# A change to a kernel

A Trainium2 kernel in raw Bass. Each change is traced through the code before it is run; then its result is given, and at the end why.

## The inputs

The reference program's inputs, by name, type and shape:

~~~text
x: float32 [4, 1024, 256]
ctx_768: float32 [4, 77, 192]
mask_BxS2_bf1: bool [4, 77]
L0_xattn_Wq: float32 [256, 256]
L0_xattn_bq: float32 [256]
L0_xattn_Wk: float32 [192, 256]
L0_xattn_bk: float32 [256]
L0_xattn_Wv: float32 [192, 256]
L0_xattn_bv: float32 [256]
L0_xattn_Wo: float32 [256, 256]
L0_xattn_bo: float32 [256]
L0_ffn_w_gate: float32 [768, 256]
L0_ffn_w_up: float32 [768, 256]
L0_ffn_w_down: float32 [256, 768]
L1_xattn_g_norm: float32 [256]
L1_xattn_null_kv: float32 [2, 64]
L1_xattn_Wq: float32 [256, 1024]
L1_xattn_Wkv: float32 [192, 2048]
L1_xattn_Wout: float32 [1024, 256]
L1_xattn_g_out: float32 [256]
L1_ffn_W: float32 [8, 256, 256]
L1_ffn_b: float32 [8, 256]
L1_ffn_Wg: float32 [8, 256]
L1_ffn_bg: float32 [8]
~~~

## The kernel

This version passes the check below. Parts that the changes do not touch are left out, as marked.

~~~python
from contextlib import ExitStack
import concourse.bass as bass
from concourse import mybir
from concourse.alu_op_type import AluOpType as ALU
F32 = mybir.dt.float32
F32R = mybir.dt.float32r
I16 = mybir.dt.int16
U16 = mybir.dt.uint16
U8 = mybir.dt.uint8
ACT = mybir.ActivationFunctionType
AX = mybir.AxisListType
RMAX = bass.bass_isa.ReduceOp.max
P = 128
B, SEQ, D = 4, 1024, 256
NKEY, CD = 77, 192
H = 16
NT = B * SEQ // P
TPB = SEQ // P
KT = D // P
CK = CD // 96
CP = CD // CK
KP = 80
QW = 4 * KP
SW = H * KP
NJ = SW // P
# ... lines 26 to 35 left out
class At:
    def __init__(self, t0, i=None):
        self.t0, self.i = t0, i
    def __add__(self, k):
        return At(self.t0 + k, self.i)
    def of(self, f):
        if self.i is None:
            return f(self.t0)
        return self.i * (f(self.t0 + 2) - f(self.t0)) + f(self.t0)
# ... lines 45 to 48 left out
    def batch(self):
# ... lines 50 to 53 left out
    def ok(self):
        return 0 <= self.t0 < NT
# ... lines 56 to 63 left out
class Slots:
    def __init__(self, order):
        self.order = order
        self.at = {x: n for n, x in enumerate(order)}
    def bank(self, kind, t, k=0):
        return self.at[kind, t.t0, k] % 2
    def before(self, kind, t, k=0):
# ... lines 71 to 73 left out
        kd, tt, kk = self.order[n - 2]
        return kd, t + (tt - t.t0), kk
# ... lines 76 to 94 left out
def _program(nc, stack, x, ctx_kv, mask, w, out, upto):
# ... lines 96 to 98 left out
    xs = sbuf(stack, "xs", [P, NT * D])
    ident = sbuf(stack, "ident", [P, P])
    mhalf = sbuf(stack, "mhalf", [P, 1])
    hstat = sbuf(stack, "hstat", [P, NT * 2])
    hrstd = sbuf(stack, "hrstd", [P, NT])
    hamax = sbuf(stack, "hamax", [P, NT])
    psel = sbuf(stack, "psel", [P, 2, HJ, 3])
    ctxT = sbuf(stack, "ctxT", [CP, CK, B, KP])
    def xt(t):
        return xs[:, bass.ds(t.n * D, D)] if t.i is not None else xs[:, t.t0 * D:(t.t0 + 1) * D]
    def col(a, t, n=1):
        return a[:, bass.ds(t.n * n, n)] if t.i is not None else a[:, t.t0 * n:t.t0 * n + n]
# ... lines 111 to 128 left out
    with ExitStack() as st:
# ... lines 130 to 138 left out
        with nc.Block() as block:
# ... lines 140 to 158 left out
            def _(pool):
                pool.memset(ident[:], 0.0).then_inc(s_id, 1)
# ... lines 161 to 164 left out
                pool.affine_select(out=ident[:], in_=ident[:], compare_op=ALU.not_equal, fill=1.0, base=0,
# ... lines 166 to 185 left out
            def _(pe):
                pe.wait_ge(s_ctx, 80)
                pe.wait_ge(s_id, 5)
                for k in range(CK):
                    for b in range(B):
                        last = pe.transpose(pb[k][0:CP, b * KP:b * KP + NKEY], ctx[:, b, k * CP:(k + 1) * CP],
                                            ident[0:NKEY, 0:NKEY])
# ... lines 193 to 199 left out
                for n, (b, j) in enumerate((b, j) for b in range(B) for j in range(NJ)):
# ... lines 201 to 211 left out
            def _(dve):
# ... lines 213 to 232 left out
                for n, (b, j) in enumerate((b, j) for b in range(B) for j in range(NJ)):
# ... lines 234 to 247 left out
    attention(nc, stack, sem, sbuf, xt, col, 0, dict(
        s_x=s_x, ident=ident, mhalf=mhalf, wq=wq0, bq=bq0, wo=wo0, bo=bo0, keys=keys0, vals=vals0,
# ... lines 250 to 252 left out
    if upto >= 2:
        ffn(nc, sem, old, sbuf, xs, dict(w, ident=ident, mhalf=mhalf, hstat=hstat, hrstd=hrstd, hamax=hamax))
    if upto >= 3:
        old, sem = sem, Sems(nc)
        with ExitStack() as att1:
            p1 = prepare1(nc, att1, sem, old, sbuf, dict(w, ident=ident, ctxT=ctxT, psel=psel, mask=mask))
            attention(nc, stack, sem, sbuf, xt, col, 1, dict(p1, ident=ident, mhalf=mhalf))
    if upto >= 4:
        return moe(nc, stack, sem, sbuf, xs, xt, col, dict(w, ident=ident, mhalf=mhalf), out)
    finish(nc, stack, xs, out, sem)
def prepare1(nc, st, sem, retired, sbuf, c):
    OD = H * D1
# ... lines 265 to 270 left out
    keysh = sbuf(st, "keysh", [P, B, KT, SW], F32R)
    keysl = sbuf(st, "keysl", [P, B, KT, SW], F32R)
# ... lines 273 to 276 left out
    with ExitStack() as tp:
# ... lines 278 to 297 left out
        with nc.Block() as block:
# ... lines 299 to 315 left out
            def _(pool):
                pool.memset(mb[:], 0.0).then_inc(s_id3, 1)
                for r in range(3):
                    last = pool.tensor_copy(id3[:, r, :], c["ident"][0:NKEY, 0:KP])
# ... lines 320 to 325 left out
            def _(pe):
                pe.wait_ge(s_in, 64)
                for m in range(NM // 2):
                    if m >= 2:
                        pe.wait_ge(s_wTe, m - 1)
                    for n in range(2):
                        for k in range(KT):
                            last = pe.transpose(WT[m % 2][:, (2 * n + k) * P:(2 * n + k + 1) * P],
                                                wq[:, k, (2 * m + n) * P:(2 * m + n + 1) * P], c["ident"][:])
# ... lines 335 to 376 left out
            def _(act):
                act.wait_ge(s_m, 96)
                act.mul(gsc[:], gsc[:], D1 ** -0.5).then_inc(s_Ah, 1)
                for m in range(NM // 2):
                    act.wait_ge(s_wT, m + 1)
                    act.copy(wqT[:, 2 * m:2 * m + 2, :].rearrange("p m n -> p (m n)"), WT[m % 2][:]).then_inc(s_wTe, 1)
                for n in range(4 * NM):
# ... lines 384 to 387 left out
                    act.activation(keysh[:, :, k, h * KP:(h + 1) * KP],
# ... lines 389 to 391 left out
            def _(dve):
# ... lines 393 to 398 left out
                dve.tensor_tensor(nsel[:], c["psel"][:, 1], c["psel"][:, 0], ALU.subtract).then_inc(s_nv, 1)
# ... lines 400 to 412 left out
                def remainder(n):
                    m, hh, k = n // 4, n // 2 % 2, n % 2
                    h = 2 * m + hh
                    dve.wait_ge(s_Ah, n + 2)
                    hi = keysh[:, :, k, h * KP:(h + 1) * KP]
                    dve.scalar_tensor_tensor(keysl[:, :, k, h * KP:(h + 1) * KP],
                                             AB[n % 2][:, 0:B * KP].rearrange("p (b k) -> p b k", b=B),
                                             gsc[:, k:k + 1], hi.bitcast(F32), ALU.mult,
                                             ALU.subtract).then_inc(s_Al, 1)
                for m in range(NM):
# ... lines 423 to 442 left out
                    for n in range(4 * m, 4 * m + 4):
                        remainder(n)
    retired.stack.close()
    return dict(keysh=keysh, keysl=keysl, vals=vals, wo=wo, gout=gout)
# ... lines 447 to 456 left out
def attention(nc, stack, sem, sbuf, xt, col, layer, c):
    L1 = layer == 1
    dh = D1 if L1 else D0
    OD = H * dh
    NO = OD // P
    PH = 1 if L1 else 2
    NC = NO // 4 if L1 else 1
    sb = [0, 1, 2, 0] if L1 else [0, 1, 2, 3]
    PTS = [range(0, 4), range(4, 8), range(8, 10)]
# ... lines 466 to 468 left out
    s_stat, s_aggr, s_veps, s_rstd, s_xn = s("stat"), s("aggr"), s("veps"), s("rstd"), s("xn")
    s_xT, s_xTe, s_q, s_qe, s_S = s("xT"), s("xTe"), s("q"), s("qe"), s("S")
    s_mx, s_clip, s_U, s_sh, s_P = s("mx"), s("clip"), s("U"), s("sh"), s("P")
    s_PT, s_PTe, s_PV, s_rec, s_O = s("PT"), s("PTe"), s("PV"), s("rec"), s("O")
    s_oT, s_oTe, s_y, s_xb, s_x1 = s("oT"), s("oTe"), s("y"), s("xb"), s("x1")
# ... lines 474 to 490 stand in the diff
            S, R, PV, M = ps[0:3], ps[3:5], ps[5:7], ps[7]
        else:
            S, R, PV, M = ps[0:4], ps[4:6], ps[6:7], ps[7]
        stats = sbuf(st, tag + "stats", [P, 2, 6])
        xag = sbuf(st, tag + "xag", [P, 2, 2])
        xve = sbuf(st, tag + "xve", [P, 2])
        xrs = sbuf(st, tag + "xrs", [P, 2])
        xn = [sbuf(st, f"{tag}xn{i}", [P, D]) for i in range(2)]
        xnT = [sbuf(st, f"{tag}xnT{i}", [P, KT, P], F32R if L1 else F32) for i in range(2)]
        xnl = [sbuf(st, f"{tag}xnl{i}", [P, KT, P], F32R) for i in range(2)] if L1 else None
        qT = None if L1 else [sbuf(st, f"{tag}qT{i}", [P, KT, P]) for i in range(2)]
        mx = [sbuf(st, f"{tag}mx{i}", [P, H]) for i in range(2)]
        U = [sbuf(st, f"{tag}U{i}", [P, SW]) for i in range(2)]
        PTs = [sbuf(st, f"{tag}PT{i}", [P, NJ, P]) for i in range(2)]
        rc = [sbuf(st, f"{tag}rc{i}", [P, H]) for i in range(2)]
        o = [sbuf(st, f"{tag}o{i}", [P, OD]) for i in range(2)]
        oT = [sbuf(st, f"{tag}oT{i}", [P, NO, P]) for i in range(2)]
        st2 = sbuf(st, tag + "st2", [P, 2, 6])
        yag = sbuf(st, tag + "yag", [P, 2, 2])
        hb = None if L1 else sbuf(st, tag + "hb", [P, 2, D])
        if L1:
            yb = [sbuf(st, f"{tag}yb{i}", [P, D]) for i in range(2)]
            yve = sbuf(st, tag + "yve", [P, 2])
            yrs = sbuf(st, tag + "yrs", [P, 2])
        def ring_wait(pe, kind, t, k=0):
            prev = ring.before(kind, t, k)
            if prev is not None:
                pe.wait_ge(*freed[prev[0]](prev[1], prev[2]))
            return R[ring.bank(kind, t, k)]
# ... lines 520 to 575 stand in the diff
                            r = ring_wait(pe, "PT", t, k)
                            for n, j in enumerate(js):
                                last = pe.transpose(r[:, n * P:(n + 1) * P], U[t.p][:, j * P:(j + 1) * P],
# ... lines 579 to 588 stand in the diff
                            for k in range(KT):
                                last = pe.matmul(M[:, m * P:(m + 1) * P], c["wq"][:, k, m * P:(m + 1) * P],
                                                 xnT[a.p][:, k, :], start=(k == 0), stop=(k == KT - 1))
                        last.then_inc(s_q, 1)
                    a = t + -1
                    if a.ok():
# ... lines 595 to 602 stand in the diff
                            y = M
                        for k in range(NO):
                            last = pe.matmul(y[:, 0:D], oT[a.p][:, k, :], c["wo"][:, k, :],
                                             start=(k == 0), stop=(k == NO - 1))
                        last.then_inc(s_y, 1)
                    if t.ok():
                        if t.t0 >= 1:
                            pe.wait_ge(s_O, t.of(lambda n: n))
                        for k, js in enumerate(PTS):
                            pe.wait_ge(s_PTe, t.of(lambda n: 3 * n + k + 1))
                            for j in js:
                                h0, nh = tile_heads(j)
                                h0 += 8 * (j // HJ)
                                if L1:
                                    row = t.batch * (NJ * (3 * D1 + 3)) + j * (3 * D1 + 3)
                                    vals = c["vals"][:].rearrange("p b j e -> p (b j e)")
                                    hl = h0 % 8
                                    pe.matmul(PV[j // HJ][:, hl * D1:(hl + nh) * D1], PTs[t.p][:, j, :],
                                              vals[:, bass.ds(row, nh * D1)], start=(j % HJ == 0),
                                              stop=(j % HJ == HJ - 1), skip_group_check=True)
                                    last = pe.matmul(M[:, h0:h0 + nh], PTs[t.p][:, j, :],
                                                     vals[:, bass.ds(row + 3 * D1, nh)], start=(j == 0),
                                                     stop=(j == NJ - 1), skip_group_check=True)
                                    continue
                                E = D0 + 1
                                last = pe.matmul(
                                    PV[0][:, h0 * E:(h0 + nh) * E], PTs[t.p][:, j, :],
                                    c["vals"][:].rearrange("p b j h e -> p (b j h e)")[
                                        :, bass.ds(t.batch * (NJ * 3 * E) + j * 3 * E, nh * E)],
                                    start=(j == 0), stop=(j == NJ - 1), skip_group_check=True)
                        last.then_inc(s_PV, 1)
                pipeline(pe, body, FIRST, LAST, LO, HI)
# ... lines 635 to 641 stand in the diff
                            act.wait_ge(s_S, a.of(lambda n: 4 * (n - 1)))
                        elif a.t0 >= 2:
                            act.wait_ge(s_q, a.of(lambda n: n - 1))
                        act.copy(xnT[a.p][:].rearrange("p k n -> p (k n)"),
                                 R[ring.bank("xT", a)][:, 0:D]).then_inc(s_xTe, 1)
                    a = t + -1
                    if a.ok():
                        if a.t0 >= 2:
                            act.wait_ge(s_y, a.of(lambda n: n - 1))
                        for kk in range(NC):
                            act.wait_ge(s_oT, a.of(lambda n: NC * n + kk + 1))
# ... lines 653 to 672 stand in the diff
                            act.wait_ge(s_S, a.of(lambda n: 4 * (n - 1)))
                        for m in range(KT):
# ... lines 675 to 681 stand in the diff
                            act.activation(U[a.p][:], U[a.p][:], ACT.Exp).then_inc(s_P, 1)
                        else:
                            act.wait_ge(s_sh, a.of(lambda n: 2 * n + 2))
                            act.activation(U[a.p][:, 0:2 * QW], U[a.p][:, 0:2 * QW], ACT.Exp).then_inc(s_P, 1)
                            act.wait_ge(s_mx, a.of(lambda n: 4 * n + 4))
                            for h in range(8, H):
                                v = U[a.p][:, h * KP:(h + 1) * KP]
                                last = act.activation(v, v, ACT.Exp, bias=mx[a.p][:, h:h + 1])
                            last.then_inc(s_P, 1)
                pipeline(act, body, FIRST, LAST, LO, HI)
            @block.gpsimd
            def _(pool):
                def rsqrt(t, ve, rs, s_ve, s_rs):
                    pool.wait_ge(s_ve, t.of(lambda n: n + 1))
# ... lines 696 to 709 stand in the diff
                        pool.wait_ge(s_xn, t.of(lambda n: n + 1))
                        pool.tensor_tensor(xt(t), xt(t), c["bo"][:], ALU.add).then_inc(s_xb, 1)
                    a = t + -1
                    if a.ok() and L1:
                        rsqrt(a, yve, yrs, s_ve2, s_rs2)
                    a = t + -2
                    if a.ok() and L1:
                        pool.wait_ge(s_h, a.of(lambda n: n + 1))
                        pool.tensor_tensor(yb[a.p][:], yb[a.p][:], c["gout"][:], ALU.mult).then_inc(s_yg, 1)
                        pool.wait_ge(s_yg, a.of(lambda n: n + 1))
                        pool.tensor_tensor(xt(a), xt(a), yb[a.p][:], ALU.add).then_inc(s_x1, 1)
# ... lines 721 to 728 stand in the diff
                        def quad(g):
                            return S[sb[g]][:, 0:QW].rearrange("p (h k) -> p h k", k=KP)
                        def top(g):
                            dve.wait_ge(s_S, a.of(lambda n: 4 * n + g + 1))
                            dve.tensor_reduce(mx[a.p][:, 4 * g:4 * g + 4], quad(g), AX.X, ALU.max).then_inc(s_mx, 1)
                        def shift(g):
                            dve.wait_ge(s_mx, a.of(lambda n: 4 * n + g + 1))
                            dve.tensor_tensor(U[a.p][:, g * QW:(g + 1) * QW].rearrange("p (h k) -> p h k", k=KP),
                                              quad(g), mx[a.p][:, 4 * g:4 * g + 4].unsqueeze(2).broadcast_to([P, 4, KP]),
                                              ALU.subtract).then_inc(s_U, 1)
                        top(0)
                        top(1)
# ... lines 741 to 748 stand in the diff
                            dve.wait_ge(s_PT, a.of(lambda n: 3 * (n - 1)))
                        def clip(g):
                            dve.wait_ge(s_S, a.of(lambda n: 4 * n + g + 1))
                            dve.tensor_scalar(U[a.p][:, g * QW:(g + 1) * QW], S[g][:, 0:QW], CLAMP, -CLAMP, ALU.min,
                                              ALU.max).then_inc(s_clip, 1)
                        def neg_top(g):
                            dve.wait_ge(s_clip, a.of(lambda n: 4 * n + g + 1))
                            dve.tensor_reduce(mx[a.p][:, 4 * g:4 * g + 4],
                                              U[a.p][:, g * QW:(g + 1) * QW].rearrange("p (h k) -> p h k", k=KP),
# ... lines 758 to 762 left out
                        neg_top(1)
                        clip(3)
                        neg_top(2)
                        neg_top(3)
                    a = t + -1
                    if a.ok() and not L1:
# ... lines 769 to 775 stand in the diff
                            dve.wait_ge(s_xT, b.of(lambda n: n - 1))
                        if a.ok() and not L1:
# ... lines 778 to 791 stand in the diff
                            if not b.ok():
                                dve.wait_ge(s_x1, a.of(lambda n: n + 1))
                            dve.bn_stats(st2[:, a.p, :], xt(a)).then_inc(s_st2, 1)
# ... lines 795 to 801 stand in the diff
                    if a.ok() and L1:
                        dve.wait_ge(s_rs2, a.of(lambda n: n + 1))
                        dve.tensor_scalar(yb[a.p][:], yb[a.p][:], yag[:, a.p, 0:1], yrs[:, a.p:a.p + 1],
                                          ALU.subtract, ALU.mult).then_inc(s_h, 1)
# ... lines 806 to 813 stand in the diff
                        dve.wait_ge(s_rec, t.of(lambda n: n + 1))
                        if t.t0 >= 2:
                            dve.wait_ge(s_oT, t.of(lambda n: NC * (n - 1)))
                        statistics_done()
                        for g in range(2):
                            last = dve.tensor_tensor(
# ... lines 820 to 822 left out
                        last.then_inc(s_O, 1)
                    if t.ok() and not L1:
                        dve.wait_ge(s_PV, t.of(lambda n: n + 1))
# ... lines 826 to 828 left out
                        if t.t0 >= 2:
                            dve.wait_ge(s_oT, t.of(lambda n: n - 1))
                        statistics_done()
                        dve.tensor_tensor(o[t.p][:].rearrange("p (h d) -> p h d", d=D0), pv[:, :, 0:D0],
                                          rc[t.p][:].unsqueeze(2).broadcast_to([P, H, D0]),
                                          ALU.mult).then_inc(s_O, 1)
                    if (t + -1).ok():
# ... lines 836 to 845 stand in the diff
                        dve.tensor_scalar(yve[:, a.p:a.p + 1], yag[:, a.p, 1:2], EPS, None, ALU.add).then_inc(s_ve2, 1)
                    elif a.ok():
                        dve.wait_ge(s_ag2, a.of(lambda n: n + 1))
                        dve.tensor_scalar(hb[:, a.p, :], xt(a), yag[:, a.p, 0:1], None, ALU.subtract).then_inc(s_h, 1)
                        dve.tensor_copy(col(c["hstat"], a, 2), yag[:, a.p, :])
# ... lines 851 to 857 stand in the diff
                            dve.tensor_scalar(xve[:, a.p:a.p + 1], xag[:, a.p, 1:2], 1.0 + EPS, EPS * EPS, ALU.mult,
                                              ALU.add).then_inc(s_veps, 1)
                        else:
                            dve.tensor_scalar(xve[:, a.p:a.p + 1], xag[:, a.p, 1:2], EPS, None,
                                              ALU.add).then_inc(s_veps, 1)
                if not L1:
                    for b in range(B):
                        dve.wait_ge(c["s_x"][b], 16)
                pipeline(dve, body, FIRST, LAST, LO, HI)
def ffn(nc, sem, retired, sbuf, xs, c):
# ... lines 868 to 887 left out
    with ExitStack() as st:
# ... lines 889 to 900 left out
        ps = [st.enter_context(nc.psum_tensor(f"f_ps{i}", [P, 512], F32)) for i in range(8)]
        T, R, Y = ps[0:2], ps[2:6], ps[6:8]
        (sh, ih, sup, kup, sga, kga, ssl, ksl, spr, kpr, tmp, sps) = [sc[:, i:i + 1] for i in range(12)]
        with ExitStack() as sw:
# ... lines 905 to 920 left out
            def bank(n):
                return R[n % 4][:].rearrange("p (k n) -> p k n", k=2)
            hstat = c["hstat"][:].rearrange("p (t c) -> p t c", c=2)
            with nc.Block() as block:
                @block.gpsimd
                def _(pool):
                    pool.wait_ge(s_ln, 1)
                    pool.tensor_tensor(c["hrstd"][:], c["hrstd"][:], c["mhalf"][:].broadcast_to([P, NT]),
                                       ALU.pow).then_inc(s_ln, 1)
                @block.sync
                def _(sp):
                    for i, n in enumerate(("L0_ffn_w_up", "L0_ffn_w_gate", "L0_ffn_w_down")):
# ... lines 933 to 937 left out
                def _(dve):
# ... lines 939 to 956 left out
                    for n in range(9):
                        dve.wait_ge(s_wh, n + 1)
                        dve.tensor_tensor(split(n, False), bank(n), split(n, True).bitcast(F32),
                                          ALU.subtract).then_inc(s_wl, 1)
# ... lines 961 to 963 left out
                def _(pe):
                    for n in range(9):
# ... lines 966 to 968 left out
                        for j, src in enumerate(blocks(n)):
                            last = pe.transpose(R[n % 4][:, j * P:(j + 1) * P], src, c["ident"][:])
                        last.then_inc(s_wT, 1)
                @block.scalar
                def _(act):
                    for n in range(9):
                        act.wait_ge(s_wT, n + 1)
                        act.copy(split(n, True), bank(n)).then_inc(s_wh, 1)
# ... lines 977 to 995 left out
        def unit(n):
            return G[:, bass.ds(n * UW, UW)]
        with nc.Block() as block:
            @block.vector
            def _(dve):
# ... lines 1001 to 1007 left out
                def body(t):
                    a = t + 2
                    if 0 <= a.t0 < NCH:
                        if a.t0 >= 1:
                            dve.wait_ge(s_hT, a.of(lambda n: n))
                        for j in range(TC):
                            n = a.n * TC + j
                            last = dve.tensor_scalar(hb[:, j, :], xs[:, bass.ds(n * D, D)],
                                                     c["hstat"][:, bass.ds(n * 2, 1)],
                                                     c["hrstd"][:, bass.ds(n, 1)], ALU.subtract, ALU.mult)
# ... lines 1018 to 1021 left out
                    if 0 <= a.t0 < NCH:
# ... lines 1023 to 1025 left out
                        for k in range(KT):
                            dve.tensor_tensor(hl[a.p][:, k, :], T[k][:], hh[a.p][:, k, :].bitcast(F32),
                                              ALU.subtract).then_inc(s_hl, 1)
                    if 0 <= t.t0 < NCH:
                        for m in range(NM):
                            dve.wait_ge(s_ev, t.of(lambda n: NM * n + m + 1))
                            src = ub[:, m, :] if m < MF else G[:, bass.ds((t.n * MF + m - MF) * CW, CW)]
                            dve.tensor_reduce(amt[:, bass.ds((t.n * NM + m), 1)], src, AX.X, ALU.max,
# ... lines 1034 to 1039 left out
                for g, (scale, factor) in enumerate(((sup, kup), (sga, kga))):
# ... lines 1041 to 1058 left out
            def _(pe):
                def body(t):
                    a = t + 1
                    if 0 <= a.t0 < NCH:
# ... lines 1063 to 1065 left out
                        for k in range(KT):
                            for j in range(TC):
                                last = pe.transpose(T[k][:, j * P:(j + 1) * P], hb[:, j, k * P:(k + 1) * P],
                                                    c["ident"][:])
                        last.then_inc(s_hT, 1)
                    if 0 <= t.t0 < NCH:
                        pe.wait_ge(s_hh, t.of(lambda n: 2 * n + 2))
                        pe.wait_ge(s_hl, t.of(lambda n: 2 * n + 2))
                        for m in range(NM):
# ... lines 1075 to 1079 left out
                            for w_, h_ in pairs:
                                for k in range(KT):
                                    last = pe.matmul(R[m % 4][:], w_[:, g, k, mm * P:(mm + 1) * P], h_[t.p][:, k, :],
# ... lines 1083 to 1087 left out
            def _(act):
                def body(t):
                    a = t + 2
                    if 0 <= a.t0 < NCH:
                        act.wait_ge(s_hq, a.of(lambda n: n + 1))
                        act.copy(hb[:], hq[:]).then_inc(s_hf, 1)
                    a = t + 1
                    if 0 <= a.t0 < NCH:
# ... lines 1096 to 1098 left out
                        for k in range(KT):
                            act.copy(hh[a.p][:, k, :], T[k][:]).then_inc(s_hh, 1)
                    if 0 <= t.t0 < NCH:
                        for m in range(NM):
# ... lines 1103 to 1106 left out
                            dst = ub[:, m, :] if m < MF else G[:, bass.ds((t.n * MF + m - MF) * CW, CW)]
                            act.copy(dst, R[m % 4][:]).then_inc(s_ev, 1)
                pipeline(act, body, -2, NCH - 1, 2, 5)
            @block.sync
            def _(sp):
                with sp.Fori(0, NCH) as i:
                    sp.wait_ge(s_ev, i * NM + MF)
                    sp.dma_start(uscr[bass.ds(i * UC, UC)].rearrange("u p n -> p u n"),
# ... lines 1115 to 1117 left out
        with nc.Block() as block:
# ... lines 1119 to 1136 left out
            def _(sp):
                def load(t):
                    if t.t0 >= 2:
                        sp.wait_ge(s_uq, t.of(lambda n: n - 1))
                    sp.dma_start(ul[t.p][:], uscr[bass.ds(t.n, 1)].rearrange("u p n -> p (u n)")
# ... lines 1142 to 1149 left out
            def _(dve):
                def silu(t):
# ... lines 1152 to 1157 left out
                    dve.tensor_reduce(am2[:, bass.ds(t.n, 1)], unit(t.n), AX.X, ALU.max,
# ... lines 1159 to 1170 left out
                def product(t):
# ... lines 1172 to 1175 left out
                    dve.tensor_reduce(am3[:, bass.ds(t.n, 1)], unit(t.n), AX.X, ALU.max,
# ... lines 1177 to 1190 left out
        with nc.Block() as block:
            @block.vector
            def _(dve):
                def body(t):
                    a = t + 1
                    if 0 <= a.t0 < NCH:
                        for k in range(UC):
# ... lines 1198 to 1201 left out
                            dve.tensor_tensor(ol[a.p][:, k, :], oq[(k + a.t0) % 2][:], oh[a.p][:, k, :].bitcast(F32),
                                              ALU.subtract).then_inc(s_ol, 1)
                    if 0 <= t.t0 < NCH:
                        for j in range(TC):
                            dve.wait_ge(s_dn, t.of(lambda n: TC * n + j + 1))
                            xv = xs[:, bass.ds((t.n * TC + j) * D, D)]
# ... lines 1208 to 1211 left out
            def _(act):
                def body(t):
                    for k in range(UC):
# ... lines 1215 to 1221 left out
                        act.copy(oh[t.p][:, k, :], q[:]).then_inc(s_oh, 1)
# ... lines 1223 to 1241 left out
def moe(nc, stack, sem, sbuf, xs, xt, col, c, out):
# ... lines 1243 to 1247 left out
    s_stat, s_aggr, s_veps, s_rstd, s_xn = s("stat"), s("aggr"), s("veps"), s("rstd"), s("xn")
    s_xT, s_xh, s_xl, s_lg, s_E = s("xT"), s("xh"), s("xl"), s("lg"), s("E")
# ... lines 1250 to 1252 left out
    with ExitStack() as st:
# ... lines 1254 to 1258 left out
        ps = [st.enter_context(nc.psum_tensor(f"m_ps{i}", [P, 512], F32)) for i in range(8)]
        X, T, GL, GT, BO = ps[0:4], ps[4], ps[5], ps[6], ps[7]
        with ExitStack() as sw:
            raw = sbuf(sw, "m_raw", [P, NE, 2, D])
            rg = sbuf(sw, "m_rg", [NE, D])
            def bank(n):
                return ps[n % 4][:].rearrange("p (k o) -> p k o", k=KT)[:, :, 0:D if n < NE else NE]
            def part(w_, n):
                return w_[:, :, n * D:(n + 1) * D] if n < NE else w_[:, :, EW:EW + NE]
            with nc.Block() as block:
# ... lines 1269 to 1282 left out
                def _(pe):
                    pe.wait_ge(s_w, 48)
                    for n in range(NE + 1):
                        if n >= 4:
                            pe.wait_ge(s_wl, n - 3)
                        for k in range(KT):
                            if n < NE:
                                for m in range(2):
                                    last = pe.transpose(ps[n % 4][:, k * D + m * P:k * D + (m + 1) * P],
                                                        raw[:, n, m, k * P:(k + 1) * P], c["ident"][:])
                            else:
                                last = pe.transpose(ps[n % 4][:, k * D:k * D + NE], rg[:, k * P:(k + 1) * P],
                                                    c["ident"][0:NE, 0:NE])
                        last.then_inc(s_wT, 1)
                @block.scalar
                def _(act):
                    for n in range(NE + 1):
                        act.wait_ge(s_wT, n + 1)
                        act.copy(part(wh, n), bank(n)).then_inc(s_wh, 1)
                @block.vector
                def _(dve):
                    for n in range(NE + 1):
                        dve.wait_ge(s_wh, n + 1)
                        dve.tensor_tensor(part(wl, n), bank(n), part(wh, n).bitcast(F32),
                                          ALU.subtract).then_inc(s_wl, 1)
        stats = sbuf(st, "m_stats", [P, 2, 6])
# ... lines 1309 to 1311 left out
        xn = [sbuf(st, f"m_xn{i}", [P, D]) for i in range(2)]
# ... lines 1313 to 1326 left out
        FIRST, LAST, LO, HI = -4, NT - 1, 4, 27
        def product(pe, a, o_, cols):
            n = 0
            for x_, w_ in ((xh, wh), (xl, wh), (xh, wl)):
                for k in range(KT):
                    last = pe.matmul(o_, x_[a.p][:, k, :], w_[:, k, cols], start=(n == 0), stop=(n == 3 * KT - 1))
                    n += 1
            return last
        with nc.Block() as block:
            @block.tensor
            def _(pe):
                def body(t):
# ... lines 1339 to 1344 left out
                    if a.ok():
                        pe.wait_ge(s_xl, a.of(lambda n: n + 1))
# ... lines 1347 to 1357 left out
                    if a.ok():
                        pe.wait_ge(s_xn, a.of(lambda n: n + 1))
                        if a.t0 >= 1:
                            pe.wait_ge(s_xl, a.of(lambda n: n))
                        for k in range(KT):
                            last = pe.transpose(T[:, k * P:(k + 1) * P], xn[a.p][:, k * P:(k + 1) * P], c["ident"][:])
                        last.then_inc(s_xT, 1)
# ... lines 1365 to 1368 left out
                    if a.ok():
# ... lines 1370 to 1372 left out
                        pe.transpose(GT[0:NE, 0:P], g[a.p][:], c["ident"][:]).then_inc(s_gT, 1)
                pipeline(pe, body, FIRST, LAST, LO, HI)
            @block.scalar
            def _(act):
                def body(t):
# ... lines 1378 to 1382 left out
                    if a.ok():
                        act.wait_ge(s_xT, a.of(lambda n: n + 1))
                        if a.t0 >= 2:
                            act.wait_ge(s_E, a.of(lambda n: NB * (n - 1)))
                        act.copy(xh[a.p][:].rearrange("p k n -> p (k n)"), T[:, 0:D]).then_inc(s_xh, 1)
                    a = t + 1
                    if a.ok():
# ... lines 1390 to 1392 left out
                        act.copy(gT[a.p][:], GT[0:NE, 0:P]).then_inc(s_gTe, 1)
                pipeline(act, body, FIRST, LAST, LO, HI)
            @block.gpsimd
            def _(pool):
# ... lines 1397 to 1402 left out
                pipeline(pool, body, FIRST, LAST, LO, HI)
            @block.sync
            def _(sp):
                with sp.Fori(0, NT // TPB) as b:
                    sp.wait_ge(s_acc, b * ((NE + 1) * TPB) + (NE + 1) * TPB)
                    sp.dma_start(out.rearrange("b (t p) d -> b p t d", p=P)[bass.ds(b, 1)]
                                 .rearrange("b p t d -> p (b t) d"),
                                 xs[:, bass.ds(b * (TPB * D), TPB * D)].rearrange("p (t d) -> p t d", d=D)
# ... lines 1411 to 1413 left out
            def _(dve):
                dve.wait_ge(s_c, 32 + NE)
                def body(t):
                    a = t + 1
                    if a.ok():
# ... lines 1419 to 1429 left out
                        dve.tensor_scalar(ls[p][:], lg[p][:], m1[p][:, 0:1], None, ALU.subtract).then_inc(s_sh, 1)
# ... lines 1431 to 1455 left out
                    if a.ok():
# ... lines 1457 to 1459 left out
                        dve.tensor_tensor(xl[a.p][:].rearrange("p k n -> p (k n)"), T[:, 0:D],
                                          xh[a.p][:].rearrange("p k n -> p (k n)").bitcast(F32),
                                          ALU.subtract).then_inc(s_xl, 1)
# ... lines 1463 to 1466 left out
                    if a.ok():
                        dve.bn_stats(stats[:, a.p, :], xt(a)).then_inc(s_stat, 1)
                        dve.wait_ge(s_stat, a.of(lambda n: n + 1))
                    if b.ok():
                        dve.wait_ge(s_rstd, b.of(lambda n: n + 1))
                        if b.t0 >= 2:
                            dve.wait_ge(s_xT, b.of(lambda n: n - 1))
                        dve.tensor_scalar(xn[b.p][:], xt(b), ag[:, b.p, 0:1], rstd[:, b.p:b.p + 1],
                                          ALU.subtract, ALU.mult).then_inc(s_xn, 1)
                    if a.ok():
                        dve.bn_aggr(ag[:, a.p, :], stats[:, a.p, :]).then_inc(s_aggr, 1)
                        dve.wait_ge(s_aggr, a.of(lambda n: n + 1))
                        dve.tensor_scalar(ve[:, a.p:a.p + 1], ag[:, a.p, 1:2], EPS, None, ALU.add).then_inc(s_veps, 1)
                pipeline(dve, body, FIRST, LAST, LO, HI)
# ... lines 1481 to 1503 left out
~~~

## The check

Each version is built for the chip and then run in the instruction-level simulator with its race detector on. The run must end, and the outputs must be finite and agree with the reference within bounds. A version can fail by a data race, a semaphore race, a deadlock, NaN or inf, wrong values, a read of memory that it has not written, or a refusal by the build. The simulator fills memory that was never written with NaN and refuses most reads of bytes that still belong to an earlier tile.

## Change 1, to the kernel above

~~~diff
--- before.py
+++ after.py
@@ -474,17 +474,17 @@
     s_st2, s_ag2, s_ve2, s_rs2, s_h = s("st2"), s("ag2"), s("ve2"), s("rs2"), s("h")
     s_y2, s_yg, s_xl = s("y2"), s("yg"), s("xl")
     order = []
-    for t in range(-2, NT + 1):
-        order += [("xT", t + 2, 0)] * (0 <= t + 2 < NT)
+    for t in range(-3, NT + 1):
+        order += [("PT", t, k) for k in range(3)] * (0 <= t < NT)
+        order += [("xT", t + 3, 0)] * (0 <= t + 3 < NT)
         order += [("oT", t - 1, k) for k in range(NC)] * (0 <= t - 1 < NT)
-        order += [("PT", t, k) for k in range(3)] * (0 <= t < NT)
         order += [("y", t - 1, 0)] * (L1 and 0 <= t - 1 < NT)
     ring = Slots(order)
     freed = {"xT": lambda t, k: (s_xl if L1 else s_xTe, t.of(lambda n: n + 1)),
              "oT": lambda t, k: (s_oTe, t.of(lambda n: NC * n + k + 1)),
              "PT": lambda t, k: (s_PTe, t.of(lambda n: 3 * n + k + 1)),
              "y": lambda t, k: (s_y2, t.of(lambda n: n + 1))}
-    LO, HI, FIRST, LAST = 4, 27, -4, NT + 1
+    LO, HI, FIRST, LAST = 3, 26, -5, NT + 1
     with ExitStack() as st:
         ps = [st.enter_context(nc.psum_tensor(f"{tag}ps{i}", [P, 512], F32)) for i in range(8)]
         if L1:
@@ -520,56 +520,31 @@
         with nc.Block() as block:
             @block.tensor
             def _(pe):
+                def scores(a, g):
+                    b = a.batch
+                    if L1:
+                        if g == 3:
+                            pe.wait_ge(s_U, a.of(lambda n: 4 * n + 1))
+                        elif a.t0 >= 1:
+                            pe.wait_ge(s_U, a.of(lambda n: 4 * n - 4 + (4 if g == 0 else g + 1)))
+                        n = 0
+                        for x_, k_ in ((xnT, "keysh"), (xnl, "keysh"), (xnT, "keysl")):
+                            for k in range(KT):
+                                last = pe.matmul(
+                                    S[sb[g]][:, 0:QW], x_[a.p][:, k, :],
+                                    c[k_][:].rearrange("p b m n -> p (b m n)")[
+                                        :, bass.ds(b * (KT * SW) + k * SW + g * QW, QW)],
+                                    start=(n == 0), stop=(n == 3 * KT - 1))
+                                n += 1
+                        last.then_inc(s_S, 1)
+                        return
+                    if a.t0 >= 1:
+                        pe.wait_ge(s_clip, a.of(lambda n: 4 * n - 4 + g + 1))
+                    pe.matmul(S[sb[g]][:, 0:QW], qT[a.p][:, g // 2, :],
+                              c["keys"][:].rearrange("p b m h k -> p (b m h k)")[
+                                  :, bass.ds(b * (KT * 8 * KP) + g * QW, QW)],
+                              start=True, stop=True).then_inc(s_S, 1)
                 def body(t):
-                    a = t + 1
-                    if a.ok():
-                        if L1:
-                            pe.wait_ge(s_xTe, a.of(lambda n: n + 1))
-                            pe.wait_ge(s_xl, a.of(lambda n: n + 1))
-                        else:
-                            pe.wait_ge(s_qe, a.of(lambda n: n + 1))
-                        b = a.batch
-                        for g in range(4):
-                            if L1:
-                                if g == 3:
-                                    pe.wait_ge(s_U, a.of(lambda n: 4 * n + 1))
-                                elif a.t0 >= 1:
-                                    pe.wait_ge(s_U, a.of(lambda n: 4 * n - 4 + (4 if g == 0 else g + 1)))
-                                n = 0
-                                for x_, k_ in ((xnT, "keysh"), (xnl, "keysh"), (xnT, "keysl")):
-                                    for k in range(KT):
-                                        last = pe.matmul(
-                                            S[sb[g]][:, 0:QW], x_[a.p][:, k, :],
-                                            c[k_][:].rearrange("p b m n -> p (b m n)")[
-                                                :, bass.ds(b * (KT * SW) + k * SW + g * QW, QW)],
-                                            start=(n == 0), stop=(n == 3 * KT - 1))
-                                        n += 1
-                                last.then_inc(s_S, 1)
-                                continue
-                            if a.t0 >= 1:
-                                pe.wait_ge(s_clip, a.of(lambda n: 4 * n - 4 + g + 1))
-                            pe.matmul(S[sb[g]][:, 0:QW], qT[a.p][:, g // 2, :],
-                                      c["keys"][:].rearrange("p b m h k -> p (b m h k)")[
-                                          :, bass.ds(b * (KT * 8 * KP) + g * QW, QW)],
-                                      start=True, stop=True).then_inc(s_S, 1)
-                    a = t + 2
-                    if a.ok():
-                        pe.wait_ge(s_xn, a.of(lambda n: n + 1))
-                        r = ring_wait(pe, "xT", a)
-                        for k in range(KT):
-                            last = pe.transpose(r[:, k * P:(k + 1) * P], xn[a.p][:, k * P:(k + 1) * P],
-                                                c["ident"][:])
-                        last.then_inc(s_xT, 1)
-                    a = t + -1
-                    if a.ok():
-                        pe.wait_ge(s_O, a.of(lambda n: n + 1))
-                        for kk in range(NC):
-                            r = ring_wait(pe, "oT", a, kk)
-                            for k in range(NO // NC):
-                                n = kk * (NO // NC) + k
-                                last = pe.transpose(r[:, k * P:(k + 1) * P], o[a.p][:, n * P:(n + 1) * P],
-                                                    c["ident"][:])
-                            last.then_inc(s_oT, 1)
                     if t.ok():
                         pe.wait_ge(s_P, t.of(lambda n: PH * (n + 1)))
                         for k, js in enumerate(PTS):
@@ -579,10 +554,40 @@
                                                     c["ident"][:])
                             last.then_inc(s_PT, 1)
                     a = t + 2
+                    if a.ok():
+                        if L1:
+                            pe.wait_ge(s_xTe, a.of(lambda n: n + 1))
+                            pe.wait_ge(s_xl, a.of(lambda n: n + 1))
+                        else:
+                            pe.wait_ge(s_qe, a.of(lambda n: n + 1))
+                        for g in range(3):
+                            scores(a, g)
+                    a = t + 3
+                    if a.ok():
+                        pe.wait_ge(s_xn, a.of(lambda n: n + 1))
+                        r = ring_wait(pe, "xT", a)
+                        for k in range(KT):
+                            last = pe.transpose(r[:, k * P:(k + 1) * P], xn[a.p][:, k * P:(k + 1) * P],
+                                                c["ident"][:])
+                        last.then_inc(s_xT, 1)
+                    a = t + -1
+                    if a.ok():
+                        pe.wait_ge(s_O, a.of(lambda n: n + 1))
+                        for kk in range(NC):
+                            r = ring_wait(pe, "oT", a, kk)
+                            for k in range(NO // NC):
+                                n = kk * (NO // NC) + k
+                                last = pe.transpose(r[:, k * P:(k + 1) * P], o[a.p][:, n * P:(n + 1) * P],
+                                                    c["ident"][:])
+                            last.then_inc(s_oT, 1)
+                    a = t + 2
+                    if a.ok():
+                        scores(a, 3)
+                    a = t + 3
                     if a.ok() and not L1:
                         pe.wait_ge(s_xTe, a.of(lambda n: n + 1))
-                        if a.t0 >= 4:
-                            pe.wait_ge(s_x1, a.of(lambda n: n - 3))
+                        if a.t0 >= 5:
+                            pe.wait_ge(s_x1, a.of(lambda n: n - 4))
                         elif a.t0 >= 1:
                             pe.wait_ge(s_qe, a.of(lambda n: n))
                         for m in range(KT):
@@ -595,8 +600,8 @@
                         pe.wait_ge(s_oTe, a.of(lambda n: NC * (n + 1)))
                         if L1:
                             y = ring_wait(pe, "y", a)
-                        elif a.t0 + 3 < NT:
-                            pe.wait_ge(s_qe, a.of(lambda n: n + 4))
+                        elif a.t0 + 4 < NT:
+                            pe.wait_ge(s_qe, a.of(lambda n: n + 5))
                         else:
                             pe.wait_ge(s_x1, a.of(lambda n: n))
                         if not L1:
@@ -635,7 +640,14 @@
             @block.scalar
             def _(act):
                 def body(t):
-                    a = t + 2
+                    if t.ok():
+                        if t.t0 >= 2:
+                            act.wait_ge(s_PV, t.of(lambda n: n - 1))
+                        for k, js in enumerate(PTS):
+                            act.wait_ge(s_PT, t.of(lambda n: 3 * n + k + 1))
+                            act.copy(PTs[t.p][:, js[0]:js[-1] + 1, :].rearrange("p j n -> p (j n)"),
+                                     R[ring.bank("PT", t, k)][:, 0:len(js) * P]).then_inc(s_PTe, 1)
+                    a = t + 3
                     if a.ok():
                         act.wait_ge(s_xT, a.of(lambda n: n + 1))
                         if a.t0 >= 2 and L1:
@@ -653,20 +665,13 @@
                             w_ = OD // NC
                             act.copy(oT[a.p][:].rearrange("p k n -> p (k n)")[:, kk * w_:(kk + 1) * w_],
                                      R[ring.bank("oT", a, kk)][:, 0:w_]).then_inc(s_oTe, 1)
-                    if t.ok():
-                        if t.t0 >= 2:
-                            act.wait_ge(s_PV, t.of(lambda n: n - 1))
-                        for k, js in enumerate(PTS):
-                            act.wait_ge(s_PT, t.of(lambda n: 3 * n + k + 1))
-                            act.copy(PTs[t.p][:, js[0]:js[-1] + 1, :].rearrange("p j n -> p (j n)"),
-                                     R[ring.bank("PT", t, k)][:, 0:len(js) * P]).then_inc(s_PTe, 1)
                     a = t + -1
                     if a.ok() and L1:
                         act.wait_ge(s_y, a.of(lambda n: n + 1))
                         if a.t0 >= 2:
                             act.wait_ge(s_x1, a.of(lambda n: n - 1))
                         act.copy(yb[a.p][:], R[ring.bank("y", a)][:, 0:D]).then_inc(s_y2, 1)
-                    a = t + 2
+                    a = t + 3
                     if a.ok() and not L1:
                         act.wait_ge(s_q, a.of(lambda n: n + 1))
                         if a.t0 >= 2:
@@ -675,7 +680,7 @@
                             last = act.activation(qT[a.p][:, m, :], M[:, m * P:(m + 1) * P], ACT.Identity,
                                                   bias=c["bq"][:, m:m + 1], scale=D0 ** -0.5)
                         last.then_inc(s_qe, 1)
-                    a = t + 1
+                    a = t + 2
                     if a.ok():
                         if L1:
                             act.wait_ge(s_U, a.of(lambda n: 4 * n + 4))
@@ -696,14 +701,14 @@
                     pool.tensor_tensor(rs[:, t.p:t.p + 1], ve[:, t.p:t.p + 1], c["mhalf"][:],
                                        ALU.pow).then_inc(s_rs, 1)
                 def body(t):
-                    a = t + 1
+                    a = t + 2
                     if a.ok() and not L1:
                         for g in range(2):
                             pool.wait_ge(s_mx, a.of(lambda n: 4 * n + g + 1))
                             v = U[a.p][:, g * QW:(g + 1) * QW].rearrange("p (h k) -> p h k", k=KP)
                             pool.tensor_tensor(v, v, mx[a.p][:, 4 * g:4 * g + 4].unsqueeze(2).broadcast_to([P, 4, KP]),
                                                ALU.add).then_inc(s_sh, 1)
-                    a = t + 4
+                    a = t + 5
                     if a.ok():
                         rsqrt(a, xve, xrs, s_veps, s_rstd)
                     if t.ok() and not L1:
@@ -721,8 +726,15 @@
                 pipeline(pool, body, FIRST, LAST, LO, HI)
             @block.vector
             def _(dve):
+                def remainder(a):
+                    dve.wait_ge(s_xTe, a.of(lambda n: n + 1))
+                    if a.t0 >= 2:
+                        dve.wait_ge(s_S, a.of(lambda n: 4 * (n - 1)))
+                    dve.tensor_tensor(xnl[a.p][:].rearrange("p k n -> p (k n)"), R[ring.bank("xT", a)][:, 0:D],
+                                      xnT[a.p][:].rearrange("p k n -> p (k n)").bitcast(F32),
+                                      ALU.subtract).then_inc(s_xl, 1)
                 def body(t):
-                    a = t + 1
+                    a = t + 2
                     if a.ok() and L1:
                         if a.t0 >= 2:
                             dve.wait_ge(s_PT, a.of(lambda n: 3 * (n - 1)))
@@ -741,8 +753,11 @@
                         shift(0)
                         top(2)
                         shift(1)
+                        shift(2)
+                    if L1 and (t + 3).ok():
+                        remainder(t + 3)
+                    if L1 and a.ok():
                         top(3)
-                        shift(2)
                         shift(3)
                     if a.ok() and not L1:
                         if a.t0 >= 2:
@@ -769,7 +784,7 @@
                         dve.wait_ge(s_y, a.of(lambda n: n + 1))
                         dve.wait_ge(s_xb, a.of(lambda n: n + 1))
                         dve.tensor_tensor(xt(a), M[:, 0:D], xt(a), ALU.add).then_inc(s_x1, 1)
-                    b = t + 3
+                    b = t + 4
                     if b.ok():
                         dve.wait_ge(s_rstd, b.of(lambda n: n + 1))
                         if b.t0 >= 2:
@@ -778,14 +793,6 @@
                             dve.wait_ge(s_x1, a.of(lambda n: n + 1))
                         dve.tensor_scalar(xn[b.p][:], xt(b), xag[:, b.p, 0:1], xrs[:, b.p:b.p + 1],
                                           ALU.subtract, ALU.mult).then_inc(s_xn, 1)
-                    a = t + 2
-                    if a.ok() and L1:
-                        dve.wait_ge(s_xTe, a.of(lambda n: n + 1))
-                        if a.t0 >= 2:
-                            dve.wait_ge(s_S, a.of(lambda n: 4 * (n - 1)))
-                        dve.tensor_tensor(xnl[a.p][:].rearrange("p k n -> p (k n)"), R[ring.bank("xT", a)][:, 0:D],
-                                          xnT[a.p][:].rearrange("p k n -> p (k n)").bitcast(F32),
-                                          ALU.subtract).then_inc(s_xl, 1)
                     a = t + -1
                     if a.ok():
                         if not L1:
@@ -795,7 +802,7 @@
                         else:
                             dve.wait_ge(s_y2, a.of(lambda n: n + 1))
                             dve.bn_stats(st2[:, a.p, :], yb[a.p][:]).then_inc(s_st2, 1)
-                    a = t + 4
+                    a = t + 5
                     if a.ok():
                         dve.bn_stats(stats[:, a.p, :], xt(a)).then_inc(s_stat, 1)
                     a = t + -2
@@ -806,8 +813,8 @@
                     def statistics_done():
                         if (t + -1).ok():
                             dve.wait_ge(s_st2, (t + -1).of(lambda n: n + 1))
-                        if (t + 4).ok():
-                            dve.wait_ge(s_stat, (t + 4).of(lambda n: n + 1))
+                        if (t + 5).ok():
+                            dve.wait_ge(s_stat, (t + 5).of(lambda n: n + 1))
                     if t.ok() and L1:
                         dve.wait_ge(s_PV, t.of(lambda n: n + 1))
                         dve.reciprocal(rc[t.p][:], M[:, 0:H]).then_inc(s_rec, 1)
@@ -836,10 +843,10 @@
                         if not t.ok():
                             statistics_done()
                         dve.bn_aggr(yag[:, 1 - t.p, :], st2[:, 1 - t.p, :]).then_inc(s_ag2, 1)
-                    if (t + 4).ok():
+                    if (t + 5).ok():
                         if not t.ok():
                             statistics_done()
-                        dve.bn_aggr(xag[:, t.p, :], stats[:, t.p, :]).then_inc(s_aggr, 1)
+                        dve.bn_aggr(xag[:, 1 - t.p, :], stats[:, 1 - t.p, :]).then_inc(s_aggr, 1)
                     a = t + -1
                     if a.ok() and L1:
                         dve.wait_ge(s_ag2, a.of(lambda n: n + 1))
@@ -851,7 +858,7 @@
                         dve.wait_ge(s_h, a.of(lambda n: n + 1))
                         dve.tensor_reduce(col(c["hamax"], a), hb[:, a.p, :], AX.X, ALU.max,
                                           apply_absolute_value=True)
-                    a = t + 4
+                    a = t + 5
                     if a.ok():
                         dve.wait_ge(s_aggr, a.of(lambda n: n + 1))
                         if L1:
~~~

### Trace

Step 1. The hunks in order.
- `order`: PT(t) now leads, xT moves to t+3, and oT and y stay at t-1. `LO, HI, FIRST` become 3, 26, -5.
- PE: `scores(a, g)` is factored out and touches S banks, s_U, s_clip and s_S. The body becomes PT(t), scores(t+2, 0..2), xT(t+3), oT(t-1), scores(t+2, 3). For layer 0, q is at t+3 and its s_x1 and s_qe constants move by one.
- ACT: PT copies go first, xTe and qe move to t+3, and Exp moves to t+2.
- Pool: the layer 0 shift moves to t+2 and rsqrt to t+5.
- DVE: `remainder(t+3)` sits before `top(3)`, softmax is at t+2, xn at t+4, stats and aggr at t+5, and xag uses index `1 - t.p`.

Step 2. Does the ring order match PE's issue order? For t=3 the list holds PT(3,0..2), xT(6), oT(2,k), y(2), and PE takes its slots in that same sequence. Layer 0 has 5 entries a tile. Layer 1 has 3+1+NC+1, which is 7 if NC=2; D1 is in a left-out line, while `sb` and the PV halves fit 64. Two tiles make 10 or 14 entries, so bank parity repeats every trip. The start gives xT(0), xT(1), xT(2), PT(0,0..2), xT(3), matching PE at t=-3..0. The last entries, at t=32, are oT(31) and y(31).

Step 3. Are the loop bounds sound? `pipeline` is left out; with the ffn call `-2, NCH - 1, 2, 5` the range reads as inclusive with two bodies a trip. 3..26 is 24 bodies, as 4..27 was. At t0=3, a=t-1 has t0=2, so each `a.t0 >= 2` already holds. The previous ring entries of t=3 come from t=2, which contains oT(1) and y(1), so that is steady too. At real t=26, t+5=31 is valid, and at 27 it is not and falls in the epilogue. `a.t0 >= 5` sees 6. `FIRST` = -5 gives stats(0). `batch` is left out; nothing printed ties it to an even `LO`.

Step 4. Ring frees in layer 1, middle trip t=10. xT(13) follows PT(10,1) and waits s_PTe 32. oT(9,0) follows PT(10,2). oT(9,1) follows xT(13), whose free is `s_xl` 14. y(9) follows oT(9,0). PT(11,0) follows oT(9,1), and PT(11,1) follows y(9) through s_y2. Each wait names the final reader of that bank.

Step 5. Does the s_xl wait close a cycle? PE stands at oT(9,1) before scores(12,3). DVE in body 10 runs top(0), top(1), shift(0), top(2), shift(1), shift(2), all fed by scores(12, 0..2), and then `remainder(13)`. That needs s_xTe 14, for which ACT needs xT(13), already issued by PE, and s_S 48, reached in body 9. So s_xl comes before DVE asks for scores(12,3) in `top(3)`. Had the remainder stayed after shift(3), PE and DVE would block each other; the new placement opens the circle.

Step 6. S banks in layer 1. `sb` puts g=3 on bank 0, and PE waits `4 * n + 1`, which is shift(0). The next g=0 waits for four shifts, g=1 for two and g=2 for three of the previous tile. The s_U order is still shift 0,1,2,3 and the s_mx order is still top 0,1,2,3, so moving shift(2) ahead of top(3) leaves the counts true. shift(2) waits s_mx 4n+3, given by top(2). One engine increments each semaphore.

Step 7. U has two slots. DVE at t=10 writes U for tile 12 over tile 10 and waits s_PT 3*11=33, the last transpose of tile 10. PE does PT(10) first in body 10. It needs s_P of tile 10 (ACT body 8), s_oTe and s_y2 of tile 8 (ACT body 9), and for PT(10,2) the first PT copy in ACT body 10. That copy waits s_PV 9, from PE body 8. None of these asks DVE body 10 for anything. In layer 0 the same wait implies Exp is past, hence also Pool's adds and the `mx` bias reads.

Step 8. xnT and xnl. xTe(13) overwrites tile 11. In layer 1 ACT waits s_S 48 (scores 0..11 whole), and the remainder waits the same for xnl. scores(12,3) is issued after xT(13) but reads the other parity. xTe(14) waits s_S 52, so it comes after it. In layer 0 the xnT reader is q(11), covered by s_q 12. qT for tile 13 waits s_S 48.

Step 9. M in layer 0 carries q and y. At t=10, q(13) waits s_x1 9, so y(8) has been read. y(9) waits `n + 5` = 14, so q(13) has been evacuated. Edges: q(4) at t=1 waits s_qe 4, and no y precedes it. y(0) waits s_qe 5. q(5) at t=2 waits s_x1 1. y(27) at t=28 waits s_qe 32, and y(28) at t=29 has no q and waits s_x1 28. All are reachable: ACT's qe(13) needs oTe(9), which PE transposed before q, and DVE reaches x1(9) after clips that need only scores(12).

Step 10. Could the new depth upset the statistics? stats(t+5) uses the parity of t+5, which is `1 - t.p`, so aggr is right. At t=10 xag for tile 15 overwrites tile 13, used by xn in body 9. xn(14) in body 10 precedes it and uses the other column. xve(15) is written after the wait on s_rstd 15, so Pool has read tile 13. Pool writes xrs for 15 after s_veps 16, behind xn(13). `statistics_done` names t+5 too. xn(14) over xn(12) waits s_xT 13, from PE body 9.

Step 11. Pool and residual. Pool's rsqrt(15) waits on the end of DVE body 10. DVE body 10 asks only for s_rstd 15, s_xb 10 and s_rs2 of tile 8, all Pool body 9. ACT's y2(9) waits s_x1 8, Pool's x1(7) in body 9. xt writes stay behind their readers: bo is added after s_xn, and layer 1's x1 comes at t-2.

Step 12. PSUM collisions. The Trainium skill's PSUM page says two engines on one bank and quadrant collide, reads included. The DVE remainder reads the xT bank only after s_xTe, so ACT has finished. ACT's next read there, oT(9,1), follows PE's wait on s_xl. PV and the layer 1 M are unchanged, with s_O guarding them.

Step 13. Build matters. No buffer grows and no operand changes kind. `top` and `shift` are defined under the same `a.ok() and L1` that guards their later use, and `a` is not rebound between. At t=-3 only remainder(0) runs; at t=29 there is no remainder and top(3) runs.

Step 14. No fault was found. The riskiest access is DVE's remainder read of the xT bank against oT(t-1,1); it is ordered by `freed["xT"]` on s_xl and kept from deadlock by `remainder(t + 3)` before `top(3)`. The residual doubt lies in the left-out `pipeline` and `batch`. The forecast is a pass.

Verdict before the run: it passes the check (chance of passing: 90 in 100).

### Result

The version passed the check.

## Why change 1 passed

A near version deadlocked:

~~~text
DeadlockException: Deadlock detected!
simulate(): machine quiescent with 37 timeline(s) still parked — deadlock:
  core 0 I-6252: parked on SemWait { wait: SyncWait { sync_type: semaphore, id: 234, ant_name: Some("a1_xl"), wait_mode: sem_ge_imm, wait_value: Some(5), wait_reg: None }, receive_overhead_ns: 29 }
  core 0 I-7469: parked on SemWait { wait: SyncWait { sync_type: semaphore, id: 222, ant_name: Some("a1_oT"), wait_mode: sem_ge_imm, wait_value: Some(2), wait_reg: None }, receive_overhead_ns: 8 }
[cut]
~~~

From that version to this one:

~~~diff
--- before.py
+++ after.py
@@ -727,4 +727,11 @@
             @block.vector
             def _(dve):
+                def remainder(a):
+                    dve.wait_ge(s_xTe, a.of(lambda n: n + 1))
+                    if a.t0 >= 2:
+                        dve.wait_ge(s_S, a.of(lambda n: 4 * (n - 1)))
+                    dve.tensor_tensor(xnl[a.p][:].rearrange("p k n -> p (k n)"), R[ring.bank("xT", a)][:, 0:D],
+                                      xnT[a.p][:].rearrange("p k n -> p (k n)").bitcast(F32),
+                                      ALU.subtract).then_inc(s_xl, 1)
                 def body(t):
                     a = t + 2
@@ -747,6 +754,9 @@
                         top(2)
                         shift(1)
+                        shift(2)
+                    if L1 and (t + 3).ok():
+                        remainder(t + 3)
+                    if L1 and a.ok():
                         top(3)
-                        shift(2)
                         shift(3)
                     if a.ok() and not L1:
@@ -784,12 +794,4 @@
                         dve.tensor_scalar(xn[b.p][:], xt(b), xag[:, b.p, 0:1], xrs[:, b.p:b.p + 1],
                                           ALU.subtract, ALU.mult).then_inc(s_xn, 1)
-                    a = t + 3
-                    if a.ok() and L1:
-                        dve.wait_ge(s_xTe, a.of(lambda n: n + 1))
-                        if a.t0 >= 2:
-                            dve.wait_ge(s_S, a.of(lambda n: 4 * (n - 1)))
-                        dve.tensor_tensor(xnl[a.p][:].rearrange("p k n -> p (k n)"), R[ring.bank("xT", a)][:, 0:D],
-                                          xnT[a.p][:].rearrange("p k n -> p (k n)").bitcast(F32),
-                                          ALU.subtract).then_inc(s_xl, 1)
                     a = t + -1
                     if a.ok():
~~~

The place most easily broken is layer 1's ring. In body t=1, PE issues scores(3,0..2), then xT(4), then oT(0,0) and oT(0,1), and only afterwards scores(3,3). By `order`, oT(0,1) takes the bank of xT(4), so `ring_wait` waits for s_xl 5, the remainder of tile 4.

In the near version DVE reached that remainder only after the whole softmax of tile 3. Its `top(3)` waits for s_S 16, which scores(3,3) gives. PE thus waited for DVE and DVE for PE. The message fits: "a1_xl" parked at 5 is likely PE at oT(0,1), and "a1_oT" parked at 2 is likely ACT waiting for that same transpose. The DVE wait is not among the printed lines.

The passing version calls `remainder(t + 3)` before `top(3)`. Everything ahead of it in DVE's body needs, of PE's work in that body, only the PT transposes and scores g=0..2, which PE issues before its blocking wait, and its own waits, s_xTe 5 and s_S 12, are met without scores(3,3). In the kernel before the change, PE issued all four scores ahead of the transposes, so the late remainder was harmless.

The deciding rule comes from the code: each engine's stream reaches its waits in program order, so two streams must not each place the awaited increment behind their own wait.

On a chip. No chip run of this version is shown, and a pass in the simulator leaves that open.

The trace in hindsight. The forecast was right. Step 5 decided it: it placed oT(9,1) before scores(12,3), found s_xl 14 owed by `remainder(13)`, and named the block that a remainder after shift(3) would cause. The near run shows that block at tile 4. Steps 4, 6, 7, 9 and 10 recount correctly. Step 2 took "if NC=2" from a left-out D1; the parked pair, s_xl 5 with s_oT 2, fits NC=2. Step 3 read the inclusive range of `pipeline` off another call and left `batch` open; the pass settles for the simulator that the bounds 3 and 26 work.

To carry over. When one engine's work is split around a shared-bank wait, as scores g=3 was moved behind the transposes here, check that the engine freeing that bank does so before it waits for the part that was moved later.
